# A change to a kernel

A Trainium2 kernel in raw Bass. Each change is traced through the code before it is run; then its result is given, and at the end why.

## The inputs

From the reference program:

~~~python
kernel_name = 'mk_conv_preact_d1_conv_nchw128_r4_928f8c'
_drawn_inputs = setup_inputs
def setup_inputs(seed: int=0):
    np.random.seed(seed)
    _w = jnp.asarray
    def _rec_inputs():
        import jax
        import jax.numpy as jnp
        _gk = jax.random.key(seed)
        x = -7.109e-05 + 0.9999 * jax.random.normal(jax.random.fold_in(_gk, 1), (8, 32, 64, 64), jnp.float32)
        return x
    x = _rec_inputs()
    def _L0_conv_setup():
        import jax, jax.numpy as jnp
        import numpy as np
        B, C, H, W = (8, 32, 64, 64)
        KERNELS = [1, 3, 5]
        def _dwconv(x, w, k):
            return jax.lax.conv_general_dilated(x, w, window_strides=(1, 1), padding=[(k // 2, k // 2), (k // 2, k // 2)], dimension_numbers=('NCHW', 'OIHW', 'NCHW'), feature_group_count=x.shape[1])
        key = jax.random.key(seed)
        ks = jax.random.split(key, 5)
        x = jax.random.normal(ks[0], (B, C, H, W), jnp.float32)
        w1 = jax.random.normal(ks[1], (4 * C, 1, 1, 1), jnp.float32) * 0.2
        w3 = jax.random.normal(ks[2], (4 * C, 1, 3, 3), jnp.float32) * 0.1
        w5 = jax.random.normal(ks[3], (4 * C, 1, 5, 5), jnp.float32) * 0.05
        w_proj = jax.random.normal(ks[4], (4 * C, 12 * C, 1, 1), jnp.float32) * 0.02
        return {'x': x, 'w1': w1, 'w3': w3, 'w5': w5, 'w_proj': w_proj}
    _L0_conv_all = _L0_conv_setup()
    _L0_conv_in = {k: v for k, v in _L0_conv_all.items() if k in ('w1', 'w3', 'w5', 'w_proj')}
    del _L0_conv_all
    return {'x': x, 'L0_conv_w1': _L0_conv_in['w1'], 'L0_conv_w3': _L0_conv_in['w3'], 'L0_conv_w5': _L0_conv_in['w5'], 'L0_conv_w_proj': _L0_conv_in['w_proj']}
def setup_inputs(seed=0):
    import zlib
    import numpy as np
    out = dict(_drawn_inputs(seed))
    spreads = {}
    factors = {}
    for name, (base, spread) in spreads.items():
        noise = np.random.default_rng([zlib.crc32(name.encode()), seed]).standard_normal(out[name].shape)
        drawn = base * np.exp(spread * noise) if base else spread * noise
        out[name] = jnp.asarray(drawn.astype(out[name].dtype))
    for name, factor in factors.items():
        out[name] = (out[name] * factor).astype(out[name].dtype)
    return out
~~~

## The kernel

This version passes the check below. Lines that stand in the diff are not repeated here, as marked.

~~~python
from contextlib import ExitStack
import concourse.bass as bass
from concourse import mybir
ALU = mybir.AluOpType
ACT = mybir.ActivationFunctionType
F32 = mybir.dt.float32
F32R = mybir.dt.float32r
B, C, H, W = 8, 32, 64, 64
PH, PW = H // 2, W // 2
P = 4 * C
HALF = P // 2
PAIRS = B // 2
EPS = 1e-5
BANK_ROWS = 512 // PW
BANKS = PH // BANK_ROWS
PITCH = PW + 2
# ... lines 17 to 23 stand in the diff
POOL_TAPS = [(0, 2), (-2, -2), (-2, 2), (2, -2), (2, 2), (-2, -1), (2, 1)]
POOL_N = [5, 5, 5, 6, 6, 6, 6, 6]
POOL_OF = [POOL_TAPS[:n] for n in POOL_N]
DVE_FIRST = (0, -2)
DVE_OF = [[DVE_FIRST] + [t for t in RING if t not in POOL_OF[b] + EXTRA_OF.get(b, []) + [DVE_FIRST]]
          for b in range(B)]
PE_TAPS = INNER + EXTRA
N_INNER, N_PE = len(INNER), len(PE_TAPS)
N_PROD = [len(taps) - 1 for taps in POOL_OF]
PROD_SIZE = max((PH - abs(dy)) * (PW - abs(dx)) for taps in POOL_OF for dy, dx in taps[1:])
LATE = (0, 1)
ADD_X_AT = [(4, 2), (6, 2), (7, 4)]
# ... lines 36 to 42 stand in the diff
    return sum(N_PROD[:b])
def steps_before(b):
    return sum(len(DVE_OF[n]) - 1 for n in range(b))
def w5_col(tap):
    return (tap[0] + 2) * 5 + tap[1] + 2
W3_AT, W1_AT = 25, 34
N_COEF = 35
def w3_col(tap):
    return W3_AT + (tap[0] + 1) * 3 + tap[1] + 1
def span(d, lo, hi):
    return max(lo, -d), min(hi, PH - d)
def build(nc, x, w1, w3, w5, wp, out):
    with ExitStack() as ctx:
        def sb(name, shape, dt):
            return ctx.enter_context(nc.sbuf_tensor(name, shape, dt))
        def ps(name, shape):
            return ctx.enter_context(nc.psum_tensor(name, shape, F32))
        def sem(name):
            return ctx.enter_context(nc.semaphore(name))
        X = sb("X", [P, PAIRS, PH, W], F32)
        Y = sb("Y", [P, 2, PH, PW, 2], F32)
        G = sb("G", [P, SLOTS, G_SIZE], F32)
        HI = sb("HI", [P, SLOTS, S_SIZE], F32R)
        LO = sb("LO", [P, SLOTS, S_SIZE], F32R)
        RING_SUM = sb("RING_SUM", [P, SUMS, PH, PW], F32)
        PROD = sb("PROD", [P, PRODS, PROD_SIZE], F32)
        F = sb("F", [P, 2, PH * PW], F32)
        wp_sb = sb("wp_sb", [P, 3 * P], F32)
        w_sb = sb("w_sb", [P, N_COEF], F32)
        coef = sb("coef", [P, N_COEF], F32)
        wpT = sb("wpT", [P, 3, P], F32)
        weff = sb("weff", [P, N_PE, P], F32)
        whi = sb("whi", [P, N_PE, P], F32R)
# ... lines 76 to 104 stand in the diff
        bn_done, agg_done, comb_done = sem("bn_done"), sem("agg_done"), sem("comb_done")
        stat_step, rstd_done, stats_ready = sem("stat_step"), sem("rstd_done"), sem("stats_ready")
        stat_step_in = sem("stat_step_in")
        g_ready, hi_ready = sem("g_ready"), sem("hi_ready")
        neg_ready = sem("neg_ready")
        lo_ready = [sem(f"lo_ready{b}") for b in range(B)]
        first_prod, prod_ready, prod_added = sem("first_prod"), sem("prod_ready"), sem("prod_added")
        acc_step, late_done, f_ready = sem("acc_step"), sem("late_done"), sem("f_ready")
        last_bank = sem("last_bank")
        inner_done, conv_done, y_copied = sem("inner_done"), sem("conv_done"), sem("y_copied")
        half_added, last_added, stored = sem("half_added"), sem("last_added"), sem("stored")
        row_added = [sem(f"row_added{t}") for t in range(PAIRS - 1)]
        def image(tile, b, at, rows):
            size = rows * PITCH
            return tile[:, b % SLOTS, at:at + size].rearrange("p (r c) -> p r c", c=PITCH)
        def g_image(b, r0=0, r1=PH):
            return image(G, b, (2 + r0) * PITCH, r1 - r0)[:, :, 2:PITCH]
        def g_tap(b, tap, full=False):
            dy, dx = tap
            v = image(G, b, (2 + dy) * PITCH + 2 + dx, PH)[:, :, 0:PW]
            (r0, r1), (c0, c1) = ((0, PH), (0, PW)) if full else (span(dy, 0, PH), span(dx, 0, PW))
            return v[:, r0:r1, c0:c1]
        def part(tile, tap):
            (r0, r1), (c0, c1) = span(tap[0], 0, PH), span(tap[1], 0, PW)
            return tile[:, r0:r1, c0:c1]
        def prod(b, k):
            (r0, r1), (c0, c1) = span(POOL_OF[b][k + 1][0], 0, PH), span(POOL_OF[b][k + 1][1], 0, PW)
            return PROD[:, (products_before(b) + k) % PRODS, 0:(r1 - r0) * (c1 - c0)].rearrange("p (r c) -> p r c", c=c1 - c0)
        def s_image(tile, b, r0=0, r1=PH):
            return image(tile, b, r0 * PITCH, r1 - r0)[:, :, 2:PITCH]
# ... lines 135 to 152 stand in the diff
                    p0 = HALF * par + C * i
                    dst = out[b].rearrange("c (h i) w -> i c h w", i=2)[i]
                    sp.dma_start(dst[:, r0:r1, :], X[p0:p0 + C, t, r0:r1, :]).then_inc(stored, 16)
            for t in range(PAIRS - 1):
                sp.wait_ge(row_added[t], 16)
                store(2 * t, 0, PH)
                store(2 * t + 1, 0, PH)
            for half in range(2):
                sp.wait_ge(half_added, half + 1)
                store(B - 2, half * BANK_ROWS, (half + 1) * BANK_ROWS)
            for half in range(2):
                sp.wait_ge(last_added, 2 * half + 2)
                store(B - 1, half * BANK_ROWS, (half + 1) * BANK_ROWS)
            sp.wait_ge(stored, 16 * (2 * B + 4))
        @block.gpsimd
        def _(pool):
            pool.memset(ident[:, :], 0.0).then_inc(const_step, 1)
            pool.memset(avg[:, :], 0.0).then_inc(const_step, 1)
            pool.wait_ge(const_step, 2)
            pool.affine_select(out=ident[:, :], in_=ident[:, :], compare_op=ALU.not_equal, fill=1.0,
# ... lines 173 to 178 stand in the diff
                pool.affine_select(out=a[:, :, i, :], in_=a[:, :, i, :], compare_op=ALU.not_equal, fill=0.5,
# ... lines 180 to 189 stand in the diff
            pool.memset(G[:, :, (PH + 2) * PITCH:G_SIZE], 0.0).then_inc(pads_zero, 1)
            def inv_std(n, a, b):
                pool.wait_ge(const_step, 7)
                pool.wait_ge(stat_step, n)
                pool.tensor_tensor(rstd[:, a:b], vare[:, a:b], mhalf[:, a:b], ALU.pow).then_inc(rstd_done, 1)
# ... lines 195 to 200 stand in the diff
                    pool.wait_ge(pads_zero, N_PADS)
                    pool.wait_ge(neg_ready, b)
                    at, size = 2 * PITCH + 2, PH * PITCH - 2
                    pool.dma_start(LO[:, b % SLOTS, 2:2 + size], G[:, b % SLOTS, at:at + size],
                                   accum_op=ALU.add).then_inc(lo_ready[b], 16)
                pool.wait_ge(first_prod, b + 1)
                for k in range(N_PROD[b]):
                    pool.wait_ge(prod_ready, products_before(b) + k + 1)
                    if k > 0:
                        pool.wait_ge(prod_added, products_before(b) + k)
                    dst = part(RING_SUM[:, b % SUMS, :, :], POOL_OF[b][k + 1])
                    pool.tensor_tensor(dst, dst, prod(b, k), ALU.add).then_inc(prod_added, 1)
                    if (b, k) in ADD_X_AT:
                        add_x(ADD_X_AT.index((b, k)))
            def add_x(t):
                pool.wait_ge(y_copied, 4 * (t + 1))
# ... lines 217 to 235 stand in the diff
                xr = X[0:HALF, PAIRS - 1, rows, :].rearrange("p h w -> p (h w)")
                yr = Y[0:HALF, (PAIRS - 1) % 2, rows, :, :].rearrange("p h w j -> p (h w j)")
                pool.tensor_tensor(xr, xr, yr, ALU.add).then_inc(half_added, 1)
        @block.scalar
        def _(act):
# ... lines 241 to 261 stand in the diff
                    act.wait_ge(lo_ready[b - SLOTS], 16 if b > SLOTS else 1)
                t, p0 = b // 2, HALF * (b % 2)
# ... lines 264 to 271 stand in the diff
                    act.wait_ge(inner_done, b - SLOTS + 1)
                act.activation(s_image(HI, b), g_image(b), ACT.Copy).then_inc(hi_ready, 1)
                act.wait_ge(hi_ready, b + 1)
                act.activation(s_image(LO, b), s_image(HI, b).bitcast(F32), ACT.Copy,
                               scale=-1.0).then_inc(neg_ready, 1)
            def products(b):
                if b - SUMS in LATE:
                    act.wait_ge(f_ready, b - SUMS + 1)
                elif b > SUMS:
                    act.wait_ge(acc_step, steps_before(b - SUMS) + 1)
                act.activation(RING_SUM[:, b % SUMS, :, :], g_tap(b, POOL_OF[b][0], True), ACT.Copy,
                               scale=of5(POOL_OF[b][0])).then_inc(first_prod, 1)
                for k in range(N_PROD[b]):
                    if products_before(b) + k >= PRODS:
                        act.wait_ge(prod_added, products_before(b) + k - PRODS + 1)
                    act.activation(prod(b, k), g_tap(b, POOL_OF[b][k + 1]), ACT.Copy,
                                   scale=of5(POOL_OF[b][k + 1])).then_inc(prod_ready, 1)
            def copy_y(b):
                act.wait_ge(conv_done, b + 1)
                if b >= 4:
                    act.wait_ge(row_added[b // 2 - 2], 16)
                p0 = HALF * (b % 2)
                for j in range(2):
                    act.activation(Y[p0:p0 + HALF, b // 2 % 2, :, :, j],
# ... lines 296 to 314 stand in the diff
            copy_y(B - 3)
            copy_y(B - 2)
        @block.vector
        def _(dve):
# ... lines 319 to 341 stand in the diff
                dve.tensor_tensor(dev[:, a:b], agg[:, a:b, 0], COMB[a][:, a:b, 0], ALU.subtract).then_inc(stat_step_in, 1)
# ... lines 343 to 375 stand in the diff
                if k > 0:
                    dve.wait_ge(acc_step, steps + k)
                if k == 0 and b in LATE:
                    if b > 0:
                        dve.wait_ge(f_ready, b)
                    dve.wait_ge(g_ready, 2 * b + 2)
                    dve.tensor_scalar(ACC[:, :, :], g_tap(b, tap, True), of5(tap), None,
                                      ALU.mult).then_inc(acc_step, 1)
                elif k == 0:
                    dve.wait_ge(f_ready, b)
                    dve.wait_ge(prod_added, products_before(b + 1))
                    dve.scalar_tensor_tensor(ACC[:, :, :], g_tap(b, tap, True), of5(tap), RING_SUM[:, b % SUMS, :, :],
                                             ALU.mult, ALU.add).then_inc(acc_step, 1)
                elif k < last:
                    dve.scalar_tensor_tensor(part(ACC, tap), g_tap(b, tap), of5(tap), part(ACC, tap),
                                             ALU.mult, ALU.add).then_inc(acc_step, 1)
                elif b in LATE:
                    dve.scalar_tensor_tensor(part(ACC, tap), g_tap(b, tap), of5(tap), part(ACC, tap),
                                             ALU.mult, ALU.add).then_inc(late_done, 1)
                    dve.wait_ge(late_done, LATE.index(b) + 1)
                    if b >= 2:
                        dve.wait_ge(conv_done, b - 1)
                    dve.wait_ge(prod_added, products_before(b + 1))
                    dve.tensor_tensor(f_image, ACC[:, :, :], RING_SUM[:, b % SUMS, :, :], ALU.add).then_inc(f_ready, 1)
                else:
                    if b >= 2:
# ... lines 402 to 410 stand in the diff
                    if (b, k) in between:
                        between[b, k]()
            for half in range(2):
                dve.wait_ge(last_bank, half + 1)
                r0 = half * BANK_ROWS
                for j in range(2):
                    xr = X[HALF:P, PAIRS - 1, r0:r0 + BANK_ROWS, :].rearrange("p h (w j) -> p h w j", j=2)[:, :, :, j]
                    yr = YP[HALF * j:HALF * (j + 1), 1, r0 * PW:(r0 + BANK_ROWS) * PW].rearrange("p (h w) -> p h w", w=PW)
# ... lines 419 to 435 stand in the diff
            def tap_matmuls(b, n, w, tile, start=False, banks=range(BANKS)):
                dy, dx = PE_TAPS[n]
                c0, c1 = (0, PW) if abs(dx) < 2 else span(dx, 0, PW)
                for bank in banks:
                    r0, r1 = span(dy, bank * BANK_ROWS, (bank + 1) * BANK_ROWS)
                    src = image(tile, b, (r0 + dy) * PITCH + 2 + dx, r1 - r0)[:, :, c0:c1]
                    dst = YP[:, b % 2, r0 * PW:r1 * PW].rearrange("p (r c) -> p r c", c=PW)[:, :, c0:c1]
                    mm = nc.tensor.matmul(dst, w[:, n, :], src, start=start, stop=False, skip_group_check=True)
# ... lines 444 to 455 stand in the diff
                        pe.wait_ge(y_copied, 2 * (b - 1))
# ... lines 457 to 469 stand in the diff
                for tap in extra:
                    n = PE_TAPS.index(tap)
                    tap_matmuls(b, n, whi, HI)
                    tap_matmuls(b, n, wlo, HI)
                    mm = tap_matmuls(b, n, whi, LO)
                mm.then_inc(inner_done, 1)
            def ring(b):
                pe.wait_ge(f_ready, b + 1)
                for bank in range(BANKS):
                    cols = slice(bank * 512, (bank + 1) * 512)
                    mm = nc.tensor.matmul(YP[:, b % 2, cols], wpT[:, 2, :], F[:, b % 2, cols],
                                          start=False, stop=True, skip_group_check=True)
                    if b == B - 1:
# ... lines 483 to 497 stand in the diff
                    ring(b - 1)
                low(b)
            ring(B - 1)
_INS = ["x", "L0_conv_w1", "L0_conv_w3", "L0_conv_w5", "L0_conv_w_proj"]
def kernel(**inputs):
    import numpy as _np
    import concourse.bacc as _bacc
    from concourse import mybir as _mybir
    from concourse.bass_utils import run_bass_kernel_spmd as _run
    nc = _bacc.Bacc("TRN2", target_bir_lowering=False, num_devices=1)
    arrays, args = {}, []
    for name in _INS:
        a = _np.ascontiguousarray(inputs[name])
        arrays[f"in_{name}_dram"] = a
        args.append(nc.dram_tensor(f"in_{name}_dram", a.shape, _mybir.dt.from_np(a.dtype), kind="ExternalInput").ap())
    args.append(nc.dram_tensor("out_dram", (B, C, H, W), F32, kind="ExternalOutput").ap())
    build(nc, *args)
    r = _run(nc, [arrays], core_ids=[0])
    return r.results[0]["out_dram"]
~~~

## The check

Each version is built for the chip and then run in the instruction-level simulator with its race detector on. The run must end, and the outputs must be finite and agree with the reference within bounds. A version can fail by a data race, a semaphore race, a deadlock, NaN or inf, wrong values, a read of memory that it has not written, or a refusal by the build. The simulator fills memory that was never written with NaN and refuses most reads of bytes that still belong to an earlier tile.

## Change 1, to the kernel above

~~~diff
--- before.py
+++ after.py
@@ -17,7 +17,7 @@
 G_ROWS = PH + 4
 G_SIZE = G_ROWS * PITCH + 4
 S_SIZE = PH * PITCH + 4
-INNER = [(0, 0)] + [(dy, dx) for dy in (-1, 0, 1) for dx in (-1, 0, 1) if (dy, dx) != (0, 0)]
+INNER = [(0, -1), (0, 1)] + [(dy, dx) for dy in (-1, 1) for dx in (-1, 0, 1)] + [(0, 0)]
 RING = [(dy, dx) for dy in range(-2, 3) for dx in range(-2, 3) if max(abs(dy), abs(dx)) == 2]
 EXTRA = [(1, 2), (-1, 2), (1, -2)]
 EXTRA_OF = {0: EXTRA}
@@ -36,7 +36,13 @@
 N_PADS = 7
 PRODS = 10
 TOP = BANK_ROWS + 1
-WARM = (2, 2)
+WARM = (9, 3, 6)
+CHUNK = 3
+CHUNKS = N_INNER // CHUNK
+ACT_SCALED = 6
+PARTS = 4
+STATS = 12
+COLS = 2 + PAIRS - 1
 SUMS = 3
 SLOTS = 4
 def products_before(b):
@@ -76,29 +82,42 @@
         wlo = sb("wlo", [P, N_PE, P], F32R)
         ident = sb("ident", [P, P], F32)
         ident_ph = sb("ident_ph", [P, P], F32)
+        same = sb("same", [P, P], F32)
+        mask = sb("mask", [P, PARTS], F32)
+        XS = sb("XS", [P, 2, PH * PW], F32)
+        stp = sb("stp", [P, 2, STATS], F32)
+        spread = sb("spread", [P, 2, PARTS, STATS], F32)
         wp_ph = sb("wp_ph", [P, 3, P], F32)
         avg = sb("avg", [P, P], F32)
-        mhalf = sb("mhalf", [P, PAIRS], F32)
+        mhalf = sb("mhalf", [P, COLS], F32)
         st = sb("st", [P, PAIRS, 4, 6], F32)
         agg = sb("agg", [P, PAIRS, 2], F32)
+        agg1 = sb("agg1", [P, 2, 2], F32)
         dev = sb("dev", [P, PAIRS], F32)
         dev2 = sb("dev2", [P, PAIRS], F32)
-        vare = sb("vare", [P, PAIRS], F32)
-        rstd = sb("rstd", [P, PAIRS], F32)
-        nbias = sb("nbias", [P, PAIRS], F32)
+        vare = sb("vare", [P, COLS], F32)
+        rstd = sb("rstd", [P, COLS], F32)
+        nbias = sb("nbias", [P, COLS], F32)
         YP = ps("YP", [P, 2, PH * PW])
         ACC = ps("ACC", [P, PH, PW])
         WT_PS = ps("WT_PS", [P, 512])
         SMALL = ps("SMALL", [P, 512])
-        COEF_PS = SMALL[:, 0:N_COEF]
-        COMB = [bank[:, 40:40 + 2 * PAIRS].rearrange("p (t s) -> p t s", s=2) for bank in (SMALL, SMALL, WT_PS, WT_PS)]
-        x_loaded = [sem(f"x_loaded{t}") for t in range(PAIRS)]
-        x_top = sem("x_top")
-        wp_loaded, w_loaded = sem("wp_loaded"), sem("w_loaded")
+        COEF_PS = SMALL[:, 200:200 + N_COEF]
+        SPREAD_PS = [YP[:, 1, 512 * n:512 * n + PARTS * STATS] for n in range(2)]
+        COMB = [bank[:, 400:400 + 2 * PAIRS].rearrange("p (t s) -> p t s", s=2) for bank in (SMALL, SMALL, WT_PS, WT_PS)]
+        x_loaded = [None] + [sem(f"x_loaded{t}") for t in range(1, PAIRS)]
+        image_loaded = [sem(f"image_loaded{b}") for b in range(2)]
+        xs_loaded = [sem(f"xs_loaded{n}") for n in range(3)]
+        wp_loaded, w1_loaded = sem("wp_loaded"), sem("w1_loaded")
+        w_loaded, coef_ready, coef_copied = sem("w_loaded"), sem("coef_ready"), sem("coef_copied")
+        w1_ready, w1_copied = sem("w1_ready"), sem("w1_copied")
+        stat_const, part_stats, spread_done = sem("stat_const"), sem("part_stats"), sem("spread_done")
+        spread_summed, agg1_done = sem("spread_summed"), sem("agg1_done")
+        low_zero = sem("low_zero")
         const_step, pads_zero = sem("const_step"), sem("pads_zero")
-        permuted, g_top, hi_top = sem("permuted"), sem("g_top"), sem("hi_top")
-        wt_ready, coef_ready = sem("wt_ready"), sem("coef_ready")
-        wpT_ready, coef_copied = sem("wpT_ready"), sem("coef_copied")
+        permuted, hi_top, hi_bottom = sem("permuted"), sem("hi_top"), sem("hi_bottom")
+        wt_ready, wpT_ready = sem("wt_ready"), sem("wpT_ready")
+        pool_scaled = sem("pool_scaled")
         w5_scaled, weff_step = sem("w5_scaled"), sem("weff_step")
         whi_ready, wlo_ready, extra_ready = sem("whi_ready"), sem("wlo_ready"), sem("extra_ready")
         extra_low_ready = sem("extra_low_ready")
@@ -135,18 +154,26 @@
         def of5(tap):
             return coef[:, w5_col(tap):w5_col(tap) + 1]
         block = ctx.enter_context(nc.Block())
-        def load_x(eng, t, s, r0, r1):
-            for par in range(2):
-                for i in range(2):
-                    p0 = HALF * par + C * i
-                    src = x[2 * t + par].rearrange("c (h i) w -> i c h w", i=2)[i]
-                    eng.dma_start(X[p0:p0 + C, t, r0:r1, :], src[:, r0:r1, :]).then_inc(s, 16)
+        def col(b):
+            return b if b < 2 else b // 2 + 1
+        def load_image(eng, b, s):
+            for i in range(2):
+                p0 = HALF * (b % 2) + C * i
+                src = x[b].rearrange("c (h i) w -> i c h w", i=2)[i]
+                eng.dma_start(X[p0:p0 + C, b // 2, :, :], src).then_inc(s, 16)
+        def load_parts(eng, b, c0, c1, s):
+            src = x[b].rearrange("c (k r) w -> (c k) (r w)", k=PARTS)
+            eng.dma_start(XS[:, b, c0:c1], src[:, c0:c1]).then_inc(s, 16)
         @block.sync
         def _(sp):
-            load_x(sp, 0, x_top, 0, PH // 2)
-            load_x(sp, 0, x_loaded[0], PH // 2, PH)
-            for t in range(1, PAIRS):
-                load_x(sp, t, x_loaded[t], 0, PH)
+            load_parts(sp, 0, 0, 512, xs_loaded[0])
+            load_parts(sp, 0, 512, 1024, xs_loaded[1])
+            load_image(sp, 0, image_loaded[0])
+            sp.dma_start(w_sb[:, W1_AT:N_COEF], w1.rearrange("c a h w -> c (a h w)")).then_inc(w1_loaded, 16)
+            load_parts(sp, 1, 0, 1024, xs_loaded[2])
+            load_image(sp, 1, image_loaded[1])
+            for b in range(2, B):
+                load_image(sp, b, x_loaded[b // 2])
             def store(b, r0, r1):
                 t, par = b // 2, b % 2
                 for i in range(2):
@@ -173,6 +200,12 @@
                                base=0, pattern=[[-1, P]], channel_multiplier=1).then_inc(const_step, 1)
             pool.affine_select(out=avg[:, :], in_=avg[:, :], compare_op=ALU.not_equal, fill=0.5,
                                base=0, pattern=[[-1, P]], channel_multiplier=1).then_inc(const_step, 1)
+            pool.memset(same[:, :], 0.0).then_inc(stat_const, 1)
+            for k in range(PARTS):
+                pool.wait_ge(stat_const, k + 1)
+                v = same[:, :].rearrange("p (n c) -> p n c", c=C)
+                pool.affine_select(out=v, in_=v, compare_op=ALU.not_equal, fill=1.0, base=-k,
+                                   pattern=[[0, P // C], [-PARTS, C]], channel_multiplier=1).then_inc(stat_const, 1)
             a = avg[:, :].rearrange("p (b i c) -> p b i c", b=2, i=2)
             for i in range(2):
                 pool.wait_ge(const_step, 4 + i)
@@ -180,10 +213,10 @@
                                    base=-C * (1 - i), pattern=[[-HALF, 2], [-1, C]],
                                    channel_multiplier=1).then_inc(const_step, 1)
             pool.memset(mhalf[:, :], -0.5).then_inc(const_step, 1)
-            for tile in (HI, LO):
-                v = tile[:, :, 0:PH * PITCH].rearrange("p b (r c) -> p b r c", c=PITCH)
+            for tile, n in ((HI, SLOTS), (LO, SLOTS - 1)):
+                v = tile[:, 0:n, 0:PH * PITCH].rearrange("p b (r c) -> p b r c", c=PITCH)
                 pool.memset(v[:, :, :, 0:2].bitcast(F32), 0.0).then_inc(pads_zero, 1)
-                pool.memset(tile[:, :, PH * PITCH:S_SIZE].bitcast(F32), 0.0).then_inc(pads_zero, 1)
+                pool.memset(tile[:, 0:n, PH * PITCH:S_SIZE].bitcast(F32), 0.0).then_inc(pads_zero, 1)
             v = G[:, :, 0:G_ROWS * PITCH].rearrange("p b (r c) -> p b r c", c=PITCH)
             pool.memset(v[:, :, 2:PH + 2, 0:2], 0.0).then_inc(pads_zero, 1)
             pool.memset(G[:, :, 0:2 * PITCH], 0.0).then_inc(pads_zero, 1)
@@ -195,6 +228,10 @@
             def sum_ring(b):
                 pool.wait_ge(hi_ready, b + 1)
                 if b == 0:
+                    pool.wait_ge(hi_top, 2)
+                    pool.wait_ge(hi_bottom, 1)
+                    pool.wait_ge(g_ready, 2)
+                    pool.wait_ge(pads_zero, N_PADS)
                     pool.tensor_tensor(s_image(LO, b), g_image(b), s_image(HI, b).bitcast(F32),
                                        ALU.subtract).then_inc(lo_ready[0], 1)
                 else:
@@ -217,19 +254,26 @@
                 pool.dma_start(X[:, t, :, :].rearrange("p h w -> p (h w)"),
                                Y[:, t % 2, :, :, :].rearrange("p h w j -> p (h w j)"),
                                accum_op=ALU.add).then_inc(row_added[t], 16)
+            pool.wait_ge(wpT_ready, 3)
+            pool.wait_ge(coef_copied, 1)
+            for n in range(ACT_SCALED, N_INNER):
+                pool.tensor_scalar(weff[:, n, :], wpT[:, 2, :], of5(PE_TAPS[n]), None, ALU.mult).then_inc(pool_scaled, 1)
             inv_std(1, 0, 1)
+            for k in range(CHUNKS):
+                taps = slice(k * CHUNK, (k + 1) * CHUNK)
+                pool.wait_ge(whi_ready, k + 1)
+                pool.tensor_tensor(wlo[:, taps, :], weff[:, taps, :],
+                                   whi[:, taps, :].bitcast(F32), ALU.subtract).then_inc(wlo_ready, 1)
+            inv_std(2, 1, 2)
+            sum_ring(0)
             pool.wait_ge(extra_ready, 1)
             pool.tensor_tensor(wlo[:, N_INNER:N_PE, :], weff[:, N_INNER:N_PE, :],
                                whi[:, N_INNER:N_PE, :].bitcast(F32), ALU.subtract).then_inc(extra_low_ready, 1)
-            pool.wait_ge(whi_ready, 1)
-            pool.tensor_tensor(wlo[:, 0:N_INNER, :], weff[:, 0:N_INNER, :],
-                               whi[:, 0:N_INNER, :].bitcast(F32), ALU.subtract).then_inc(wlo_ready, 1)
-            sum_ring(0)
-            inv_std(2, 1, 2)
+            inv_std(3, 2, 3)
             for b in range(1, B):
                 sum_ring(b)
                 if b == 1:
-                    inv_std(3, 2, PAIRS)
+                    inv_std(4, 3, COLS)
             pool.wait_ge(y_copied, 2 * (B - 1))
             for half in range(2):
                 rows = slice(half * BANK_ROWS, (half + 1) * BANK_ROWS)
@@ -241,21 +285,26 @@
             act.dma_start(wp_sb[:, :], wp.rearrange("o c a b -> o (c a b)")).then_inc(wp_loaded, 16)
             act.dma_start(w_sb[:, 0:W3_AT], w5.rearrange("c a h w -> c (a h w)")).then_inc(w_loaded, 16)
             act.dma_start(w_sb[:, W3_AT:W1_AT], w3.rearrange("c a h w -> c (a h w)")).then_inc(w_loaded, 16)
-            act.dma_start(w_sb[:, W1_AT:N_COEF], w1.rearrange("c a h w -> c (a h w)")).then_inc(w_loaded, 16)
             act.wait_ge(wt_ready, 1)
             for k in range(3):
                 act.activation(wpT[:, k, :].rearrange("p (j i o) -> p j i o", j=2, i=2),
                                WT_PS[:, k * P:(k + 1) * P].rearrange("p (i j o) -> p j i o", j=2, i=2),
                                ACT.Copy).then_inc(wpT_ready, 1)
+            act.wait_ge(coef_ready, 1)
+            act.activation(coef[:, 0:W1_AT], COEF_PS[:, 0:W1_AT], ACT.Copy).then_inc(coef_copied, 1)
             act.wait_ge(wpT_ready, 3)
             act.wait_ge(coef_copied, 1)
             def scale_w5(n0, n1):
                 for n in range(n0, n1):
                     act.activation(weff[:, n, :], wpT[:, 2, :], ACT.Copy,
                                    scale=of5(PE_TAPS[n])).then_inc(w5_scaled, 1)
-            scale_w5(0, N_PE)
-            act.wait_ge(w5_scaled, N_PE)
-            act.activation(whi[:, N_INNER:N_PE, :], weff[:, N_INNER:N_PE, :], ACT.Copy).then_inc(extra_ready, 1)
+            scale_w5(0, 5)
+            act.wait_ge(weff_step, CHUNK)
+            act.activation(whi[:, 0:CHUNK, :], weff[:, 0:CHUNK, :], ACT.Copy).then_inc(whi_ready, 1)
+            def high_half(r0, r1, j, done):
+                src = X[0:HALF, 0, r0:r1, :].rearrange("p h (w j) -> p h w j", j=2)[:, :, :, j]
+                act.activation(s_image(HI, 0, r0, r1)[HALF * j:HALF * (j + 1)], src, ACT.Identity,
+                               bias=nbias[0:HALF, 0:1], scale=rstd[0:HALF, 0:1]).then_inc(done, 1)
             def normalise(b, r0, r1, done):
                 if b >= SLOTS:
                     act.wait_ge(f_ready, b - SLOTS + 1)
@@ -264,8 +313,8 @@
                 rows = X[p0:p0 + HALF, t, r0:r1, :].rearrange("p h (w j) -> p h w j", j=2)
                 for j in range(2):
                     act.activation(g_image(b, r0, r1)[HALF * j:HALF * (j + 1)], rows[:, :, :, j], ACT.Identity,
-                                   bias=nbias[p0:p0 + HALF, t:t + 1],
-                                   scale=rstd[p0:p0 + HALF, t:t + 1]).then_inc(done, 1)
+                                   bias=nbias[p0:p0 + HALF, col(b):col(b) + 1],
+                                   scale=rstd[p0:p0 + HALF, col(b):col(b) + 1]).then_inc(done, 1)
             def split(b):
                 act.wait_ge(g_ready, 2 * b + 2)
                 if b >= SLOTS:
@@ -296,19 +345,25 @@
                                    YP[HALF * j:HALF * (j + 1), b % 2, :].rearrange("p (h w) -> p h w", w=PW),
                                    ACT.Copy).then_inc(y_copied, 1)
             act.wait_ge(pads_zero, N_PADS)
+            act.wait_ge(image_loaded[0], 32)
             act.wait_ge(stats_ready, 1)
-            normalise(0, 0, TOP, g_top)
-            act.wait_ge(g_top, 2)
-            act.activation(s_image(HI, 0, 0, TOP), g_image(0, 0, TOP), ACT.Copy).then_inc(hi_top, 1)
-            normalise(0, TOP, PH, g_ready)
+            high_half(0, TOP, 0, hi_top)
+            scale_w5(5, ACT_SCALED)
+            high_half(TOP, PH, 0, hi_bottom)
+            high_half(TOP, PH, 1, hi_ready)
+            normalise(0, 0, PH, g_ready)
             act.wait_ge(g_ready, 2)
-            act.activation(s_image(HI, 0, TOP, PH), g_image(0, TOP, PH), ACT.Copy).then_inc(hi_ready, 1)
             products(0)
+            scale_w5(N_INNER, N_PE)
+            act.wait_ge(w5_scaled, ACT_SCALED + len(EXTRA))
+            act.activation(whi[:, N_INNER:N_PE, :], weff[:, N_INNER:N_PE, :], ACT.Copy).then_inc(extra_ready, 1)
             for b in range(1, B):
                 if b >= 3:
                     copy_y(b - 3)
-                if b in (2, 4):
-                    act.wait_ge(stats_ready, b // 2 + 1)
+                if b in (1, 2, 4):
+                    act.wait_ge(stats_ready, 2 if b == 1 else b // 2 + 2)
+                if b == 1:
+                    act.wait_ge(image_loaded[1], 32)
                 normalise(b, 0, PH, g_ready)
                 split(b)
                 products(b)
@@ -319,23 +374,38 @@
             def permute(dst, src):
                 dve.tensor_copy(dst.rearrange("p (j i c) -> p j i c", j=2, i=2),
                                 src.rearrange("p (i j c) -> p j i c", i=2, j=2)).then_inc(permuted, 1)
-            dve.wait_ge(const_step, 4)
+            dve.memset(LO[:, SLOTS - 1, :].bitcast(F32), 0.0).then_inc(low_zero, 1)
+            dve.wait_ge(const_step, 3)
             permute(ident_ph[:, :], ident[:, :])
+            dve.tensor_reduce(mask[:, :], ident[:, :].rearrange("p (c k) -> p k c", k=PARTS), mybir.AxisListType.X,
+                              ALU.add).then_inc(part_stats, 1)
             dve.wait_ge(wp_loaded, 16)
             for k in range(3):
                 permute(wp_ph[:, k, :], wp_sb[:, k * P:(k + 1) * P])
-            dve.wait_ge(coef_ready, 1)
-            dve.tensor_copy(coef[:, :], COEF_PS).then_inc(coef_copied, 1)
-            def bn(t, q0=0, q1=4):
-                for q in range(q0, q1):
-                    if t == 0 and q == 0:
-                        dve.wait_ge(x_top, 64)
-                    elif t == 0 and q == 2 or q == 0:
-                        dve.wait_ge(x_loaded[t], 64)
+            def bn(t):
+                dve.wait_ge(x_loaded[t], 64)
+                for q in range(4):
                     rows = X[:, t, q * PH // 4:(q + 1) * PH // 4, :].rearrange("p h w -> p (h w)")
                     dve.bn_stats(st[:, t, q, :], rows).then_inc(bn_done, 1)
+            def part_bn(b):
+                for n in range(2):
+                    if b == 0 or n == 0:
+                        dve.wait_ge(xs_loaded[n + 2 * b], 16)
+                    dve.bn_stats(stp[:, b, 6 * n:6 * n + 6], XS[:, b, 512 * n:512 * (n + 1)]).then_inc(part_stats, 1)
+                dve.wait_ge(part_stats, 2 * b + 3)
+                dve.tensor_tensor(spread[:, b, :, :], stp[:, b, None, :].to_broadcast([P, PARTS, STATS]),
+                                  mask[:, :, None].to_broadcast([P, PARTS, STATS]), ALU.mult).then_inc(spread_done, 1)
+            def part_variance(b):
+                dve.wait_ge(spread_summed, b + 1)
+                dve.bn_aggr(agg1[:, b, :], SPREAD_PS[b]).then_inc(agg1_done, 1)
+                dve.wait_ge(agg1_done, b + 1)
+                dve.tensor_scalar(vare[:, b:b + 1], agg1[:, b, 1:2], EPS, None, ALU.add).then_inc(stat_step, 1)
+            def part_bias(b):
+                dve.wait_ge(rstd_done, b + 1)
+                dve.scalar_tensor_tensor(nbias[:, b:b + 1], agg1[:, b, 0:1], -1.0, rstd[:, b:b + 1],
+                                         ALU.mult, ALU.mult).then_inc(stats_ready, 1)
             def aggregate(t):
-                dve.wait_ge(bn_done, 4 * t + 4)
+                dve.wait_ge(bn_done, 4 * t)
                 dve.bn_aggr(agg[:, t, :], st[:, t, :, :].rearrange("p q s -> p (q s)")).then_inc(agg_done, 1)
             def variance(n, a, b):
                 dve.wait_ge(comb_done, n)
@@ -343,33 +413,48 @@
                 dve.wait_ge(stat_step_in, 2 * n - 1)
                 dve.tensor_tensor(dev2[:, a:b], dev[:, a:b], dev[:, a:b], ALU.mult).then_inc(stat_step_in, 1)
                 dve.wait_ge(stat_step_in, 2 * n)
-                dve.scalar_tensor_tensor(vare[:, a:b], dev2[:, a:b], EPS, COMB[a][:, a:b, 1],
+                dve.scalar_tensor_tensor(vare[:, a + 1:b + 1], dev2[:, a:b], EPS, COMB[a][:, a:b, 1],
                                          ALU.add, ALU.add).then_inc(stat_step, 1)
             def bias(n, a, b):
-                dve.wait_ge(rstd_done, n)
-                dve.scalar_tensor_tensor(nbias[:, a:b], COMB[a][:, a:b, 0], -1.0, rstd[:, a:b],
+                dve.wait_ge(rstd_done, n + 2)
+                dve.scalar_tensor_tensor(nbias[:, a + 1:b + 1], COMB[a][:, a:b, 0], -1.0, rstd[:, a + 1:b + 1],
                                          ALU.mult, ALU.mult).then_inc(stats_ready, 1)
             def add_w3(*taps):
                 for n in taps:
-                    dve.wait_ge(w5_scaled, n + 1)
+                    if n < ACT_SCALED:
+                        dve.wait_ge(w5_scaled, n + 1)
+                    else:
+                        dve.wait_ge(pool_scaled, n - ACT_SCALED + 1)
                     dve.scalar_tensor_tensor(weff[:, n, :], wpT[:, 1, :], coef[:, w3_col(INNER[n]):w3_col(INNER[n]) + 1],
                                              weff[:, n, :], ALU.mult, ALU.add).then_inc(weff_step, 1)
+            def cast_w(k):
+                taps = slice(k * CHUNK, (k + 1) * CHUNK)
+                dve.wait_ge(weff_step, (k + 1) * CHUNK + (k == CHUNKS - 1))
+                dve.tensor_copy(whi[:, taps, :], weff[:, taps, :]).then_inc(whi_ready, 1)
+            part_bn(0)
             dve.wait_ge(wpT_ready, 3)
             dve.wait_ge(coef_copied, 1)
-            bn(0, 0, 2)
-            add_w3(0, 1, 2)
-            bn(0, 2, 4)
-            aggregate(0)
-            add_w3(3, 4)
-            variance(1, 0, 1)
-            add_w3(5, 6)
-            bias(1, 0, 1)
-            add_w3(7, 8)
-            dve.scalar_tensor_tensor(weff[:, 0, :], wpT[:, 0, :], coef[:, W1_AT:W1_AT + 1],
-                                     weff[:, 0, :], ALU.mult, ALU.add).then_inc(weff_step, 1)
-            dve.wait_ge(weff_step, N_INNER + 1)
-            dve.tensor_copy(whi[:, 0:N_INNER, :], weff[:, 0:N_INNER, :]).then_inc(whi_ready, 1)
-            bn(1)
+            add_w3(0)
+            part_variance(0)
+            add_w3(1, 2)
+            part_bias(0)
+            dve.wait_ge(stats_ready, 1)
+            dve.wait_ge(image_loaded[0], 32)
+            dve.wait_ge(pads_zero, N_PADS)
+            dve.tensor_scalar(s_image(HI, 0, 0, TOP)[HALF:P],
+                              X[0:HALF, 0, 0:TOP, :].rearrange("p h (w j) -> p h w j", j=2)[:, :, :, 1],
+                              rstd[0:HALF, 0:1], nbias[0:HALF, 0:1], ALU.mult, ALU.add).then_inc(hi_top, 1)
+            add_w3(3, 4, 5)
+            cast_w(1)
+            add_w3(6, 7, 8)
+            dve.wait_ge(weff_step, N_INNER)
+            dve.wait_ge(w1_ready, 1)
+            dve.tensor_copy(coef[:, W1_AT:N_COEF], COEF_PS[:, W1_AT:N_COEF]).then_inc(w1_copied, 1)
+            dve.wait_ge(w1_copied, 1)
+            dve.scalar_tensor_tensor(weff[:, N_INNER - 1, :], wpT[:, 0, :], coef[:, W1_AT:W1_AT + 1],
+                                     weff[:, N_INNER - 1, :], ALU.mult, ALU.add).then_inc(weff_step, 1)
+            cast_w(2)
+            part_bn(1)
             def add_tap(b, k):
                 tap, last = DVE_OF[b][k], len(DVE_OF[b]) - 1
                 steps, f_image = steps_before(b), F[:, b % 2, :].rearrange("p (h w) -> p h w", w=PW)
@@ -402,9 +487,10 @@
                         dve.wait_ge(conv_done, b - 1)
                     dve.scalar_tensor_tensor(f_image, g_tap(b, tap, True), of5(tap), ACC[:, :, :],
                                              ALU.mult, ALU.add).then_inc(f_ready, 1)
-            between = {(0, 0): lambda: aggregate(1), (0, 2): lambda: (bn(2), aggregate(2)), (0, 3): lambda: variance(2, 1, 2),
-                       (0, 4): lambda: bn(3), (0, 6): lambda: aggregate(3), (0, 5): lambda: bias(2, 1, 2),
-                       (0, 7): lambda: variance(3, 2, PAIRS), (1, 5): lambda: bias(3, 2, PAIRS)}
+            between = {(0, 0): lambda: part_variance(1), (0, 1): lambda: (part_bias(1), bn(1)),
+                       (0, 2): lambda: aggregate(1), (0, 3): lambda: bn(2),
+                       (0, 4): lambda: aggregate(2), (0, 5): lambda: variance(1, 1, 2), (0, 6): lambda: (bias(1, 1, 2), bn(3)),
+                       (0, 7): lambda: aggregate(3), (1, 0): lambda: variance(2, 2, PAIRS), (1, 3): lambda: bias(2, 2, PAIRS)}
             for b in range(B):
                 for k in range(len(DVE_OF[b])):
                     add_tap(b, k)
@@ -419,17 +505,26 @@
                     dve.tensor_tensor(xr, yr, xr, ALU.add).then_inc(last_added, 1)
         @block.tensor
         def _(pe):
-            pe.wait_ge(const_step, 4)
+            def keep_warm(tile, n):
+                nc.tensor.matmul(YP[:, 0, 0:n], tile, tile, start=True, stop=True)
+            pe.wait_ge(const_step, 3)
+            for _ in range(WARM[0]):
+                keep_warm(ident[:, :], P)
             for k in range(3):
                 pe.wait_ge(permuted, k + 2)
                 mm = nc.tensor.transpose(WT_PS[:, k * P:(k + 1) * P], wp_ph[:, k, :], ident[:, :])
             mm.then_inc(wt_ready, 1)
-            pe.wait_ge(w_loaded, 48)
-            nc.tensor.matmul(COEF_PS, ident_ph[:, :], w_sb[:, :],
-                             start=True, stop=True).then_inc(coef_ready, 1)
+            def coefficients(a, b, done):
+                nc.tensor.matmul(COEF_PS[:, a:b], ident_ph[:, :], w_sb[:, a:b], start=True, stop=True).then_inc(done, 1)
+            def sum_parts(b):
+                pe.wait_ge(spread_done, b + 1)
+                if b == 0:
+                    pe.wait_ge(stat_const, PARTS + 1)
+                nc.tensor.matmul(SPREAD_PS[b], same[:, :], spread[:, b, :, :].rearrange("p k s -> p (k s)"),
+                                 start=True, stop=True).then_inc(spread_summed, 1)
             def combine(n, a, b):
                 pe.wait_ge(const_step, 6)
-                pe.wait_ge(agg_done, b)
+                pe.wait_ge(agg_done, b - 1)
                 nc.tensor.matmul(COMB[a][:, a:b, :].rearrange("p t s -> p (t s)"), avg[:, :],
                                  agg[:, a:b, :].rearrange("p t s -> p (t s)"),
                                  start=True, stop=True).then_inc(comb_done, 1)
@@ -444,12 +539,15 @@
                 return mm
             def high(b):
                 if b == 0:
-                    for bank, rows_ready in enumerate([hi_top, hi_ready]):
-                        pe.wait_ge(rows_ready, 1)
-                        for n in range(N_INNER):
+                    pe.wait_ge(hi_top, 2)
+                    for bank, k in ((0, 0), (0, 1), (1, 0), (1, 1), (0, 2), (1, 2)):
+                        pe.wait_ge(whi_ready, k + 1)
+                        if bank == 1 and k == 0:
+                            pe.wait_ge(hi_bottom, 1)
+                            pe.wait_ge(hi_ready, 1)
+                        for n in range(k * CHUNK, (k + 1) * CHUNK):
                             tap_matmuls(b, n, whi, HI, start=(n == 0), banks=[bank])
-                    combine(2, 1, 2)
-                    pe.wait_ge(wlo_ready, 1)
+                    sum_parts(1)
                 else:
                     pe.wait_ge(hi_ready, b + 1)
                     if b >= 2:
@@ -457,13 +555,17 @@
                     for n in range(N_INNER):
                         tap_matmuls(b, n, whi, HI, start=(n == 0))
                 if b == 1:
-                    combine(3, 2, PAIRS)
+                    combine(2, 2, PAIRS)
                 for n in range(N_INNER):
+                    if b == 0 and n % CHUNK == 0:
+                        pe.wait_ge(wlo_ready, n // CHUNK + 1)
                     tap_matmuls(b, n, wlo, HI)
             def low(b):
                 pe.wait_ge(lo_ready[b], 16 if b > 0 else 1)
                 for n in range(N_INNER):
                     mm = tap_matmuls(b, n, whi, LO)
+                if b == 0:
+                    combine(1, 1, 2)
                 extra = EXTRA_OF.get(b, [])
                 if extra:
                     pe.wait_ge(extra_low_ready, 1)
@@ -483,15 +585,20 @@
                         mm.then_inc(last_bank, 1)
                 if b < B - 1:
                     mm.then_inc(conv_done, 1)
-            def keep_warm():
-                nc.tensor.matmul(YP[:, 0, 0:3 * P], ident[:, :], wp_ph[:, :, :].rearrange("p k o -> p (k o)"),
-                                 start=True, stop=True)
-            for _ in range(WARM[0]):
-                keep_warm()
-            combine(1, 0, 1)
             for _ in range(WARM[1]):
-                keep_warm()
-            pe.wait_ge(whi_ready, 1)
+                keep_warm(ident[:, :], P)
+            pe.wait_ge(w_loaded, 32)
+            coefficients(0, W1_AT, coef_ready)
+            sum_parts(0)
+            pe.wait_ge(w1_loaded, 16)
+            pe.wait_ge(coef_copied, 1)
+            coefficients(W1_AT, N_COEF, w1_ready)
+            pe.wait_ge(low_zero, 1)
+            zeros = LO[:, SLOTS - 1, :]
+            wide = zeros[:, 0:4 * 136].rearrange("p (r c) -> p r c", c=136)
+            for src in (zeros[:, 1:513], wide[:, :, 4:132], zeros[:, 0:512]):
+                for _ in range(WARM[2] // 3):
+                    nc.tensor.matmul(YP[:, 0, 0:512], zeros[:, 0:P], src, start=True, stop=True)
             for b in range(B):
                 high(b)
                 if b > 0:
~~~

### Trace

1. Hunks in order.
- INNER reordered: (0,-1), (0,1), six dy=±1 taps, then (0,0). New constants: CHUNK 3, CHUNKS 3, ACT_SCALED 6, COLS 5.
- New SBUF tiles same, mask, XS, stp, spread, agg1. COEF_PS moves to SMALL[200:235], COMB to columns 400:408, SPREAD_PS takes the two banks of YP slot 1. Many new semaphores.
- Loads: image loads per image, `load_parts` for images 0 and 1, w1 on the sync queue.
- Pool: builds `same`, pads LO slots 0-2 only, scales taps 6-8, subtracts wlo in chunks, runs four inv_std calls.
- Scalar: copies coef, casts chunk 0, writes HI of image 0 straight from X.
- Vector: zeroes LO slot 3, partial statistics, HI top half, casts 1 and 2, new `between`.
- Tensor: warm matmuls, sum_parts, chunked high(0), moved combines.

2. Loads. `"c (k r) w -> (c k) (r w)"` with k=4 gives 128 rows of 1024, matching XS[:, b]. xs_loaded[0..2] each receive one DMA, 16. image_loaded[b] gets two DMAs, 32, the value waited. x_loaded[t], t≥1, gets four, 64, as `bn` waits. w_loaded gets 32, w1_loaded 16. All waits are for full totals.

3. Partial statistics. mask[p,k] sums ident over c, so it is 1 where p%4==k. `same` is filled where p-4c-k=0, for k=0..3: same[p, 32n+c]=1 when p//4=c. The matmul yields, in every partition m, the four parts' 12 statistics of channel m%32: 48 columns, eight groups of six for bn_aggr. Each has one nonzero addend, so values survive. part_stats: mask 1, two bn_stats make 3, wait 2*0+3=3; b=1 makes 5, wait 5. stat_const reaches 1+4=5, the PE wait.

4. Columns and counts. col(b) is 0,1,2,2,3,3,4,4. variance(1,1,2) writes vare column 2, variance(2,2,4) columns 3:5. inv_std takes 0, 1, 2, 3:5 at stat_step 1,2,3,4. Bias waits n+2 = 3 and 4. Scalar waits stats_ready 1, 2 (b=1), 3 (b=2), 4 (b=4). aggregate(1..3) wait bn_done 4, 8, 12; combines wait agg_done 1 and 3. All agree.

5. Can a `whi_ready` wait be met by the wrong increment, since ScalarE (chunk 0) and VectorE (chunks 1, 2) both raise it? VectorE's cast_w(1) follows `add_w3(3, 4, 5)`, and n=5 waits w5_scaled 6. Scalar issues scale_w5(0,5), then the chunk 0 cast, then high_half, then scale_w5(5,6). The sixth w5_scaled increment therefore comes after the cast; the Trainium skill's PSUM page calls the ScalarE and VectorE queues strict FIFO. So values 1, 2, 3 mean chunks 0, 1, 2. hi_top also has two engines, but is waited only at 2, its total.

6. Weights. Taps 0-5 are scaled by Scalar, 6-8 by Pool; add_w3(6) waits pool_scaled 1, add_w3(8) waits 3. Tap (0,0) is now n=8, and w1 goes into weff[8] after weff_step 9 and w1_copied, making 10; cast_w(2) waits 9+1=10. Pool's wlo chunk k reads weff only after whi_ready k+1, when no later write of that chunk remains. Extras: w5_scaled ends at 5+1+3=9, as waited. The coef[34] write shares no byte with of5 columns 0-24 or w3 columns 25-33.

7. PSUM. SMALL: PE coefficients, Scalar copy, then PE w1 after coef_copied, then VectorE copy; combine(1) writes SMALL in low(0), after whi_ready 3, which follows that copy. WT_PS: combine(2) in high(1), long after the wpT copies. SPREAD_PS[1] is read by part_variance(1); high(1) restarts slot 1 only after hi_ready 2, hence after stats_ready 2, hence after that read. SPREAD_PS[0] is read earlier still. No open conflict.

8. high(0). Bank 0 needs rows 0-16, TOP=17, covered by hi_top 2; bank 1 adds hi_bottom and hi_ready. n=0 is dy=0, dx=-1, so it spans all rows and 32 columns of each bank with start=True; the rest accumulate. The order (0,0),(0,1),(1,0),(1,1),(0,2),(1,2) starts each bank first with k=0. HI for j=1 rows 0-16 comes from VectorE, partitions 64:128, disjoint from Scalar's 0:64. LO = G-HI waits hi_top, hi_bottom, hi_ready and g_ready, so a differing rounding of HI is compensated.

9. Who zeroes LO slot 3? VectorE's memset covers all 1092 columns; PE waits low_zero before its warm reads. `wide` uses columns 0:544, 4×128=512 elements; the 2-D output holds 512, so element counts match. Scalar first writes LO slot 3 in split(3), after copy_y(0) waited conv_done 1, which follows those PE reads. Pool's accumulating DMA for b=3 follows neg_ready. Ordered. N_PADS: 2+2+3=7.

10. Is there a cycle? part_variance(1) at (0,0) needs sum_parts(1), which PE issues before any wlo wait. Pool's inv_std(2) precedes sum_ring(0) and needs only that. wlo needs whi_ready, raised by VectorE before `between`. variance(1) at (0,5) needs combine(1), after lo_ready[0] and agg_done 1 (given at (0,2)). combine(1) precedes extra_low_ready. inv_std(3) at Pool follows the extras, which need Scalar after products(0). variance(2) at (1,0) needs combine(2), whose agg_done 3 is given at (0,7); DVE_OF[0] has 16-5-3=8 taps, so (0,7) exists. bias(2) at (1,3) needs inv_std(4), after sum_ring(1), which needs only Scalar's products(1) and Pool. Startup: part_bias(0) needs inv_std(1), which needs coef_copied, which needs PE before sum_parts(0). No cycle.

11. Overwrites of X: add_x(0) follows y_copied 4, after conv_done 1 and 2, hence after the new X reads through hi_top and Scalar's own order. XS is never rewritten.

12. Space: large tiles X 32768, Y 16384, G 19648, HI+LO 34944, RING_SUM 12288, PROD 37200, F 8192, weights about 24900, XS 8192 and small ones give near 196000 bytes, under 208 KiB.

13. Nothing followed reaches a failure. The riskiest new access is the shared whi_ready, closed by `dve.wait_ge(w5_scaled, n + 1)` at n=5. Residual doubt is the builder's view of the warm matmul over `wide` and of float32r zeros. Forecast: it should pass.

Verdict before the run: it passes the check (chance of passing: 77 in 100).

### Result

The version passed the check. It also gave the right result on a Trainium2 chip.

## Why change 1 passed

A near version failed with a data race:

~~~text
PsumBankConflict: PSUM bank conflict (core 0): Activation READ(SMALL) and the earlier PE WRITE(SMALL) both use PSUM bank 7, partitions 0-31, and nothing orders them: the earlier instruction is PE instruction #17 and engine Activation is only synchronized with PE instructions through #16.
Prior Instruction I-829 :  PE Matmult wait:S[stat_const]>=5 out=[dt.float32@SMALL_set:[[512, 128], [1, 48]]] in=[dt.float32@spread_set:[[96, 128], [1, 48]], dt.float32@same_set:[[128, 128], [1, 128]]] start_tensor_calc=True stop_tensor_calc=True tile_size=(128, 128) tile_position=(0, 0)  update:S[spread_summed]++1
[cut]
~~~

From that version to this one:

~~~diff
--- before.py
+++ after.py
@@ -104,5 +104,5 @@
         SMALL = ps("SMALL", [P, 512])
         COEF_PS = SMALL[:, 200:200 + N_COEF]
-        SPREAD_PS = [SMALL[:, n * PARTS * STATS:(n + 1) * PARTS * STATS] for n in range(2)]
+        SPREAD_PS = [YP[:, 1, 512 * n:512 * n + PARTS * STATS] for n in range(2)]
         COMB = [bank[:, 400:400 + 2 * PAIRS].rearrange("p (t s) -> p t s", s=2) for bank in (SMALL, SMALL, WT_PS, WT_PS)]
         x_loaded = [None] + [sem(f"x_loaded{t}") for t in range(1, PAIRS)]
@@ -353,4 +353,5 @@
             high_half(TOP, PH, 1, hi_ready)
             normalise(0, 0, PH, g_ready)
+            act.wait_ge(g_ready, 2)
             products(0)
             scale_w5(N_INNER, N_PE)
@@ -591,4 +592,5 @@
             sum_parts(0)
             pe.wait_ge(w1_loaded, 16)
+            pe.wait_ge(coef_copied, 1)
             coefficients(W1_AT, N_COEF, w1_ready)
             pe.wait_ge(low_zero, 1)
~~~

The easiest place to break is PSUM bank 7 (SMALL). PE issues `coefficients(0, W1_AT, coef_ready)` and then, with no wait on Scalar, `sum_parts(0)`. Meanwhile Scalar copies `COEF_PS[:, 0:W1_AT]` out of SMALL after waiting only for `coef_ready`.

The skill page on PSUM states the rule: two engines on one bank and quadrant at once collide, even at disjoint columns, so separate column ranges in SMALL would not help. Two lines keep it right. `SPREAD_PS = [YP[:, 1, 512 * n:512 * n + PARTS * STATS] for n in range(2)]` puts the sums in the two banks of YP slot 1, which Scalar's copy does not touch. `pe.wait_ge(coef_copied, 1)` holds the later w1 matmul, which does write SMALL, until the copy is done.

The near version had SPREAD_PS in SMALL. Its message names the Activation read and the PE matmul waiting `stat_const` >= 5 with 48 output columns, which is `sum_parts(0)`, as a bank 7 conflict. Activation was synchronized only through PE #16, likely the coefficient matmul. That version also lacked the `coef_copied` wait; the message does not name that second pair. How the near version behaves on a chip is not run.

YP slot 1 is free again by `high(1)`: it needs `hi_ready` 2, which follows `stats_ready` 2 and so the reads of both sums.

The trace in hindsight. The forecast was right. Step 7 decided it: it orders the w1 matmul "after coef_copied" and follows both SPREAD_PS banks to their reads. It does not say that `sum_parts(0)` can run during Scalar's coefficient copy, so the separation from SMALL is shown only implicitly. Step 13 calls the shared whi_ready the riskiest access; the near run failed on SMALL instead.

Step 10 is false in "which needs only Scalar's products(1) and Pool": `sum_ring(1)` also waits `hi_ready` 2 and `neg_ready` 1, both raised by `split(1)`. Those are Scalar increments issued before `products(1)`, so no cycle follows. Step 10 is also inexact in "wlo needs whi_ready, raised by VectorE before `between`": the first `whi_ready` increment is Scalar's chunk 0 cast, as step 5 says. That cast waits only for `weff_step` 3, which VectorE also raises before `between`, so the conclusion stands.

The result settles step 13's doubt about the warm matmul over `wide` and the float32r zeros: the build accepted them.

To carry over. When new matmul outputs are placed in an existing PSUM bank, check every other engine's read of that bank, at any columns, for a wait between it and the new write.
